# A change to a kernel

A Trainium2 kernel in raw Bass. Each change is traced through the code before it is run; then its result is given, and at the end why.

## The inputs

From the reference program:

~~~python
kernel_name = 'mk_adj_preln_d4_adj_r2_9d6167'
~~~

The reference program's inputs, by name, type and shape:

~~~text
x: float32 [4096, 128]
adj: float32 [4096, 4096]
L0_gnn_t: float32 [1]
L0_gnn_alpha: float32 [1]
L0_gnn_W: float32 [128, 128]
L0_gnn_b: float32 [128]
L1_gnn_ff0_w: float32 [2, 128, 128]
L1_gnn_ff1_w: float32 [2, 128, 128]
L1_gnn_attn_w: float32 [2, 256]
L1_gnn_g1: float32 [128]
L1_gnn_b1: float32 [128]
L1_gnn_g2: float32 [128]
L1_gnn_b2: float32 [128]
L2_gnn_cmt_weight: float32 [4096]
L2_gnn_W: float32 [128, 128]
L2_gnn_a: float32 [256]
~~~

## The kernel

This version passes the check below. Parts that the changes do not touch are left out, as marked.

~~~python
from contextlib import ExitStack
import concourse.bass as bass
from concourse import mybir
P = 128
ALU = mybir.AluOpType
ACT = mybir.ActivationFunctionType
F32 = mybir.dt.float32
U8 = mybir.dt.uint8
AX_X = mybir.AxisListType.X
EPS = 1e-5
class Steps:
    def __init__(self, eng, sem):
# ... lines 13 to 18 left out
    def then(self, ins):
        self.mark(ins)
        self.wait()
    def enter(self, turn, per_turn):
        self.start, self.per_turn, self.extra = self.done, per_turn, turn * per_turn
# ... lines 24 to 26 left out
def graph_layers(nc, x, adj, adj_t, diag, alpha, w0_t, bias0, ff0, ff0_t, ff1_t, attn, g1, b1, g2, b2,
                 w2, w2_t, a2, out, inputs1):
    N, D = x.shape
    T = N // P
    Q = 4
    S = T // Q
    QC = S * P
    DW = D + 1
    PW = D + 4
    HEADS = 2
    BANK = 512
    NB = (S + 2) // 3
    HALF = S // 2
    FIRST = 8
    RING, IDLE, SUMS, MASK = 0, 4, 5, 6
    HOMES = [0, 1, 2, 3, IDLE, MASK + 3, MASK + 4, MASK + 5, MASK + 6, MASK + 7, 0, 1, 2, 3, IDLE, SUMS, MASK + 6, MASK + 7,
             0, 1, 2, 3, IDLE, SUMS, 0, 1, 2, 3, IDLE, SUMS, 0, 1]
    DEEP = 32
    EDGE = (2, 3, 0, 1)
# ... lines 46 to 52 stand in the diff
        def sem(name):
            return ctx.enter_context(nc.semaphore(name))
        mask = sb("mask", [P, T * N], U8)
        X = sb("X", [P, T, D])
        G = sb("G", [P, 2, T, DW])
        ring = sb("ring", [P, 5, QC])
        U = sb("U", [P, S * DW])
        V = sb("V", [P, S, D])
        ident = sb("ident", [P, P])
# ... lines 62 to 66 left out
        stats = sb("stats", [P, S, 6])
        mean = sb("mean", [P, S])
        parts = sb("parts", [P, 3, S])
        var = sb("var", [P, S])
        dev = sb("dev", [P, S])
        scale = sb("scale", [P, S])
# ... lines 73 to 78 left out
        centre = ring[:, 0, 0:P]
        E = [ring[:, i, :] for i in range(EB)]
        spare = ring[:, 4, :]
        w0T = spare[:, 0:D]
# ... lines 83 to 95 left out
        dot_w = [w0T] + [spare[:, o + i * D:o + (i + 1) * D] for i in range(3)]
# ... lines 97 to 102 left out
        U3 = U[:, :].rearrange("p (s d) -> p s d", d=DW)
        flat = U[:, 0:S * D]
        g1c, b1c, g2c, b2c, alphac, restc, top, bigc, wbias, vbias = [cols[:, i:i + 1] for i in range(10)]
        twice, apart, squares = [parts[:, i, :] for i in range(3)]
# ... lines 107 to 109 left out
        hmean = cols[:, 24:25]
        seen = cols[:, 25:26]
        first_top, fall, vfix, wfix = [cols[:, i:i + 1] for i in range(26, 30)]
        warm = {ACT.Sqrt: cols[:, 30:31], ACT.Exp: cols[:, 31:32]}
        acc = ctx.enter_context(nc.psum_tensor("acc", [P, NB, BANK], F32))
        turn = ctx.enter_context(nc.psum_tensor("turn", [P, 2 * BANK], F32))
        mix = ctx.enter_context(nc.psum_tensor("mix", [P, NB, BANK], F32))
        mixed = mix[:, 0:2, :].rearrange("p b c -> p (b c)")
        mixed3 = mixed.rearrange("p (s d) -> p s d", d=D)
        one = mix[:, 2, 0:P]
        U2 = U[:, 0:QC].rearrange("p (c i) -> p c i", c=2)
        acc2 = acc[:, 0:2, :]
        SLOPE = {1: 0.01, 2: 0.01, 3: 0.2}
        rank = {1: score1[:, :, 0], 2: score1[:, :, 1], 3: score2[:, :, 0]}
        row = {1: score1[:, :, 2], 2: score1[:, :, 3], 3: score2[:, :, 1]}
        EARLY = T - S
        early_top = {1: 1, 3: 4}
        late_top = {1: 2, 2: 3, 3: 5}
        kept_rows = {1: 2, 3: 4}
        def idle(g, part):
            return G[:, g, part * S:(part + 1) * S, :].rearrange("p s d -> p (s d)")[:, 0:QC]
# ... lines 131 to 135 left out
        nothing_made = sem("nothing_made")
        x_first, centre_made = sem("x_first"), sem("centre_made")
        xt_kept, x_centred = sem("xt_kept"), sem("x_centred")
        x_loaded = [sem(f"x_loaded{q}") for q in range(Q)]
# ... lines 140 to 149 left out
        f_var, f_dev, f_scale, f_norm = sem("f_var"), sem("f_dev"), sem("f_scale"), sem("f_norm")
        f2_var, f2_dev, f2_scale, f2_in = sem("f2_var"), sem("f2_dev"), sem("f2_scale"), sem("f2_in")
        h_turned, h_wide, h_projected, h_placed = sem("h_turned"), sem("h_wide"), sem("h_projected"), sem("h_placed")
        dots_spread, dots_kept = sem("dots_spread"), sem("dots_kept")
        f_turned, f_wide, f_projected, f_placed = sem("f_turned"), sem("f_wide"), sem("f_projected"), sem("f_placed")
# ... lines 155 to 160 left out
        acc_paused = [sem(f"acc_paused{b}") for b in range(NB - 1)]
# ... lines 162 to 166 left out
        acc_summed = [sem(f"acc_summed{b}") for b in range(NB)]
# ... lines 168 to 220 left out
        def last_in(home, before=T):
# ... lines 222 to 246 left out
        def _(sp):
            def load_x(t, n, loaded):
                sp.dma_start(X[:, t:t + n, :], x[t * P:(t + n) * P, :].rearrange("(s p) d -> p s d", p=P)).then_inc(loaded, 16)
            def layer0(q, some=range(T)):
                L = FIRST
                for k in some:
# ... lines 253 to 265 left out
                    elif 0 < q:
                        if k == L - 1:
                            sp.wait_ge(acc_summed[NB - 1], q)
# ... lines 269 to 272 left out
            def layer3(q):
                for k in range(T):
                    if fixed(q):
                        if k % (DEEP // Q) == 0:
                            sp.wait_ge(e_made, (2 * Q + k // (DEEP // Q) + 1) * T)
                    else:
                        if k == T - 1:
                            sp.wait_ge(acc_summed[1], q + 4 * Q)
                        else:
# ... lines 282 to 289 stand in the diff
            layer0(0, range(2, FIRST))
            load_x(2 * S, S, x_loaded[2])
            layer0(0, range(FIRST, 2 * FIRST))
            load_x(3 * S, S, x_loaded[3])
            layer0(0, range(2 * FIRST, T))
            for q in range(1, Q):
                layer0(q)
# ... lines 297 to 320 left out
            def bring_back(q):
                if q == 0:
                    sp.wait_ge(post_done, 2 * Q)
                else:
                    sp.wait_ge(f_turned, q + Q + 1)
                sp.dma_start(V[:, :, :].rearrange("p s d -> p (s d)"), span(inputs1, q * QC, QC)).then_inc(back, 16)
# ... lines 327 to 350 left out
        def _(pool):
            nc.gpsimd.memset(ident[:, :], 0.0).then_inc(consts_made, 1)
# ... lines 353 to 362 left out
            pool.wait_ge(x_loaded[1], 16)
# ... lines 364 to 366 left out
        def _(pe):
            def products(before, k, lhs, g, done, fix, some=range(S), narrow_after=False):
                for s in some:
# ... lines 370 to 374 left out
                    mm = pe.matmul(acc[:, b, (s % 3) * DW:(s % 3) * DW + DW], lhs[:, s * P:(s + 1) * P], g,
                                   start=(k == 0 and s % 3 == 0), stop=(k == T - 1), skip_group_check=True)
                    if k == T - 1 and (s % 3 == 2 or s == S - 1):
                        mm.then_inc(acc_summed[b], 1)
                    elif s == S - 1:
                        mm.then_inc(done, 1)
                    elif fix and k == EARLY - 1 and s % 3 == 2:
                        mm.then_inc(acc_paused[b], 1)
            def wide_products(before, k, moving, g, used, fix):
                for c in range(2):
# ... lines 385 to 388 left out
                    mm = pe.matmul(acc[:, c, :], g, moving[:, c * BANK:(c + 1) * BANK], start=(k == 0), stop=(k == T - 1),
                                   skip_group_check=True)
                    if k == T - 1:
                        mm.then_inc(acc_summed[c], 1)
                    elif c == 1:
                        mm.then_inc(used, 1)
                    elif fix and k == EARLY - 1:
                        mm.then_inc(acc_paused[0], 1)
            def spread(col, dst):
                return pe.transpose(dst, col.broadcast_to([P, P]), ident[:, :])
            def turn_v():
                for s in range(S):
                    mm = pe.transpose(turn[:, s * P:(s + 1) * P], V[:, s, :], ident[:, :])
                return mm
            def feed(h, p, weights, wide, spreads, posts):
                at = p if h == 0 else Q if h == 1 else p - 2 * Q + 1
                def turned():
                    pe.wait_ge(f_norm, p + 1)
                    wait(pe, rows_kept, spreads)
                    if h == 1:
                        for s in range(S):
                            mm = pe.transpose(turn[:, s * P:(s + 1) * P], G[:, 1, (p - Q) * S + s, 0:P], ident[:, :])
                    else:
                        mm = turn_v()
                    mm.then_inc(f_turned, 1)
                def project():
                    pe.wait_ge(f_wide, at + 1)
                    wait(pe, f_placed, p if h < 3 else p - Q)
                    wait(pe, post_done, posts)
                    for s in range(S):
                        dst = mix[:, 0, s * 4:s * 4 + 4] if h == 1 else mix[:, s // 3, (s % 3) * PW:(s % 3) * PW + wide]
                        mm = pe.matmul(dst, U[:, s * P:(s + 1) * P], weights, start=True, stop=True, skip_group_check=True)
                    mm.then_inc(f_projected, 1)
                return turned, project
            def post1(h, q, spreads, feeds):
                j = q + h * Q
                def sums_back():
# ... lines 426 to 430 left out
                    for s in range(S):
                        mm = pe.matmul(mix[:, s // 3, (s % 3) * DW:(s % 3) * DW + DW], U[:, s * P:(s + 1) * P], back_w[h],
                                       start=True, stop=True, skip_group_check=True)
                    mm.then_inc(rows_back, 1)
# ... lines 435 to 438 left out
                def apply():
                    pe.wait_ge(n_wide, j + 1)
                    pe.wait_ge(f_placed, feeds)
                    for s in range(S):
                        mm = pe.matmul(mixed[:, s * P:(s + 1) * P], U[:, s * P:(s + 1) * P], ff1T[:, h, :],
                                       start=True, stop=True, skip_group_check=True)
                    mm.then_inc(ff_done, 1)
                return (sums_back, apply) if h == 0 else (sums_back, turned, apply)
            def spread_top(i):
                pe.wait_ge(top_placed, i)
                spread(top, one).then_inc(top_spread, 1)
            def spread_rows(m, feeds=0):
                wait(pe, f_wide, feeds)
                pe.wait_ge(rq_ready, m + 1)
                wait(pe, rows_kept, m)
                for s in range(S):
                    mm = spread(rq[:, s:s + 1], turn[:, s * P:(s + 1) * P])
                mm.then_inc(rows_spread, 1)
            def run(h, q, hooks):
                n = q + h * Q
                for k in range(T):
                    if h == 0:
                        pe.wait_ge(*loaded0(q, k))
                        if fixed(q) and q == 0 and k < S:
                            if k < HALF - 1:
                                pe.wait_ge(h_placed, k + 1)
                            elif k <= HALF:
                                pe.wait_ge(f_norm if k < HALF else f_placed, 1)
                        elif fixed(q) and q == 0 and k % S == 0:
                            pe.wait_ge(f_placed, k // S + 1)
                        lhs, used = tile0(q, k), slot_used
                    elif h == 4:
                        pe.wait_ge(*deep(q, k))
                        if fixed(q) and q == 0 and k % S == 0:
                            pe.wait_ge(f_norm, 4 * Q + k // S + 1)
                        lhs, used = stream3[:, k % DEEP, :], deep_used
                    else:
                        pe.wait_ge(e_made, (n - Q) * T + k + 1)
                        if fixed(q) and q == 0 and k % S == 0:
                            if h == 2:
                                pe.wait_ge(f_norm, 2 * Q + k // S + 1)
                            else:
                                pe.wait_ge(g_scaled[k // S], fixes[h])
                        lhs, used = edges(h, q)[k % len(edges(h, q))], e_used
                        if k == 0 and h != 2 and not (fixed(q) and q == 0):
                            pe.wait_ge(fixed_v, fixes[h])
                    fix = fixes[h] if h in fixes and fixed(q) and q == 0 else 0
                    before = None if fixed(n) and n == 0 else taken(h, q - 1) if not (fixed(q) and q == 0) else taken(h - 1, Q - 1)
                    if h in (1, 2, 4):
                        wide_products(before, k, lhs, G[:, h % 2, k, 0:P], used, fix)
                    else:
                        products(before, k, lhs, G[:, h % 2, k, :], used, fix, narrow_after=fixed(n) and n == 3 * Q)
# ... lines 491 to 516 stand in the diff
                for h, raw in enumerate(ff0raw + [w2raw]):
# ... lines 518 to 524 stand in the diff
                for h in range(HEADS):
                    pe.matmul(mix[:, h, 0:D], affine, back_w[h][:, 0:D], start=True, stop=True, skip_group_check=True)
                pe.matmul(mix[:, 2, 0:4], affine, qv[:, 0:4], start=True, stop=True, skip_group_check=True)\
                    .then_inc(back_summed, 1)
            def spread_dots():
                pe.wait_ge(back_placed, 1)
                for c in range(4):
                    mm = spread(qcol[:, c:c + 1], mix[:, 0, c * P:(c + 1) * P])
                mm.then_inc(dots_spread, 1)
            run(0, 1, {3: turn_weights_back, 6: spread_dots})
            for q in range(2, Q - 1):
                run(0, q, {})
            run(0, Q - 1, {23: lambda: spread_top(early_top[1]), 26: lambda: spread_rows(0)})
            def spread_fold():
                pe.wait_ge(fold_made, 1)
                pe.wait_ge(f_placed, 2 * Q)
                for s in range(S):
                    mm = spread(fold[:, s:s + 1], mixed[:, s * P:(s + 1) * P])
                mm.then_inc(fold_spread, 1)
            def turn_rows(h):
                pe.wait_ge(r_made, h)
                pe.transpose(mix[0:T, 2, 0:P], row[h], ident[:, :]).then_inc(rows_turned, 1)
            def stage1(q, more={}):
                m = kept_rows[1]
                if fixed(q) and q == 0:
                    own = feed(1, 2 * Q - 1, qcol, 4, 1, Q)
                    ks = [17, 18, 19, 21, 22, 23, 25]
                    run(1, q, at(ks, own + (lambda: spread_top(late_top[1]), lambda: spread_rows(1), spread_fold,
# ... lines 553 to 590 left out
            def post3(q):
                def sums_back():
                    pe.wait_ge(acc_taken, taken(4, q + 1))
                    for s in range(S - 1):
                        mm = pe.transpose(turn[:, s * P:(s + 1) * P], U[:, s * P:(s + 1) * P], ident[:, :])
                    mm.then_inc(sums_turned, 1)
                def columns():
                    pe.wait_ge(col_summed, q + 1)
                    pe.matmul(mix[:, 2, 0:32], gather, col_part, start=True, stop=True, skip_group_check=True).then_inc(col_gathered, 1)
# ... lines 600 to 604 left out
            for k in range(T):
                pe.wait_ge(*deep(Q - 1, k))
                for c in range(2):
# ... lines 608 to 610 left out
                    mm = pe.matmul(acc[:, c, 0:n], G[:, 0, k, 0:P], stream3[:, k, c * BANK:c * BANK + n], start=(k == 0), stop=(k == T - 1),
                                   skip_group_check=True)
                    if k == T - 1:
                        mm.then_inc(acc_summed[c], 1)
# ... lines 615 to 617 left out
            for k in range(T):
                mm = pe.matmul(acc[:, 2, 0:D], stream3[:, k, (S - 1) * P:S * P], G[:, 0, k, 0:D], start=(k == 0), stop=(k == T - 1),
                               skip_group_check=True)
                if k in hooks:
                    hooks[k]()
            mm.then_inc(last_summed, 1)
        @block.scalar
        def _(act):
            def settle():
                act.copy(seen, ident[:, 0:1])
            def ready(func):
                act.activation(warm[func], ident[:, 0:1], func)
            def normalise(dst, src, mul, add, func, done, n=S):
                for s in range(n):
                    ins = act.activation(dst(s), src(s), func, bias=add(s), scale=mul(s))
# ... lines 633 to 636 left out
            def of_v(s):
                return V[:, s, :]
            def deviation(got, n, done):
                act.wait_ge(got, n)
                act.activation(dev[:, :], var[:, :], ACT.Sqrt).then_inc(done, 1)
            def widen(got, n, done, scale_=None, bias_=None, halves=None):
                act.wait_ge(got, n)
                for c in range(2):
                    src, dst = turn[:, c * BANK:(c + 1) * BANK], U[:, c * BANK:(c + 1) * BANK]
                    if halves is not None:
                        ins = act.activation(dst, src, ACT.Identity, accum_out=hpart[c])
                    elif scale_ is not None:
                        ins = act.activation(dst, src, ACT.Identity, bias=bias_, scale=scale_)
                    else:
# ... lines 651 to 671 stand in the diff
                if h == 2:
                    act.wait_ge(rows_kept, 1)
                    settle()
                    normalise(of_v, of_x, lambda s: blocks(norms[:, 0, :], q, 1, s), lambda s: blocks(norms[:, 1, :], q, 1, s),
                              ACT.Relu, f2_in)
                    act.wait_ge(f2_in, q + Q + 1)
                    act.dma_start(span(inputs1, q * QC, QC), V[:, :, :].rearrange("p s d -> p (s d)")).then_inc(saved, 16)
                    for step in between:
                        step()
                    return
                elif fixed(p) and p == 0:
# ... lines 683 to 690 stand in the diff
                                  ACT.Relu, f_norm)
                        return
                    normalise(of_v, of_x, local(scale), local(shift), ACT.Relu, f2_in if h == 1 else f_norm)
                    if h == 1:
                        deviation(f2_var, q + 1, f2_dev)
                        act.wait_ge(f2_scale, q + 1)
                        normalise(lambda s: blocks(G[:, 1, :, :], q, 1, s)[:, 0, 0:D - 1], lambda s: V[:, s, 0:D - 1],
                                  local(scale), local(shift), ACT.Identity, f_norm)
# ... lines 699 to 701 left out
                if h == 3:
                    wait(act, half_summed, 0 if fixed(q) and q == 0 else q * 1)
                    widen(f_turned, at + 1, f_wide, halves=True)
                else:
                    widen(f_turned, at + 1, f_wide)
                for step in between:
                    step()
                act.wait_ge(f_projected, at + 1)
                if h == 1:
                    act.copy(blocks(score1, q), mix[:, 0, 0:4 * S].rearrange("p (s c) -> p s c", c=4)).then_inc(f_placed, 1)
                    return
                for b in range(NB):
                    c = width(b)
                    got = mix[:, b, 0:c * PW].rearrange("p (s d) -> p s d", d=PW)
                    ins = act.copy(blocks(G[:, h % 2, :, :], q, c, 3 * b)[:, :, 0:D], got[:, :, 0:D])
# ... lines 717 to 719 left out
            def early_exponentials(h):
                s_ = SLOPE[h]
                act.wait_ge(bias_made, early_top[h])
                act.activation(G[:, h % 2, 0:EARLY, D], rank[h][:, 0:EARLY], ACT.Exp, bias=vbias, scale=s_).then_inc(v_made, 1)
                act.activation(rank[h][:, 0:EARLY], rank[h][:, 0:EARLY], ACT.Exp, bias=wbias, scale=1.0 - s_).then_inc(w_made, 1)
                act.wait_ge(rq_shifted, fixes[h])
                act.activation(rq[:, :], rq[:, :], ACT.Exp, scale=-(1.0 - s_)).then_inc(rq_ready, 1)
            def exponentials(h):
# ... lines 728 to 730 left out
                act.activation(v_second if h == 2 else G[:, h % 2, lo:T, D], rank[h][:, lo:T], ACT.Exp, bias=vbias, scale=s_).then_inc(v_made, 1)
                act.activation(rank[h][:, lo:T], rank[h][:, lo:T], ACT.Exp, bias=wbias, scale=1.0 - s_).then_inc(w_made, 1)
                act.wait_ge(row_shifted, h)
                act.activation(row[h], row[h], ACT.Exp, scale=-(1.0 - s_)).then_inc(r_made, 1)
            def late_rows(h):
# ... lines 736 to 741 left out
                act.activation(wfix, fall, ACT.Exp, scale=1.0 - s_).then_inc(fix_made, 1)
                act.wait_ge(rows_spread, kept_rows[h])
                rows_out(late_home[h])
                if h == 1:
                    act.wait_ge(fold_spread, 1)
                    act.copy(U2[:, 0, :], mix[:, 0, :])
                    act.copy(U2[:, 1, :], mix[:, 1, :]).then_inc(fold_kept, 1)
# ... lines 749 to 754 left out
            def put_right(h):
                act.wait_ge(fix_made, fixes[h])
                act.activation(rank[h][:, 0:EARLY], rank[h][:, 0:EARLY], ACT.Copy, scale=wfix).then_inc(fixed_w, 1)
# ... lines 758 to 762 left out
            def rows_columns(m, h, q):
# ... lines 764 to 766 left out
                act.copy(rq[:, :], blocks(row[h], q)).then_inc(rq_ready, 1)
            def rows_out(home):
                act.copy(home[:, 0:BANK], turn[:, 0:BANK])
                act.copy(home[:, BANK:2 * BANK], turn[:, BANK:2 * BANK]).then_inc(rows_kept, 1)
            def keep_turned(h):
                act.wait_ge(rows_turned, h)
                act.copy(turned_rows, mix[0:T, 2, 0:P]).then_inc(rows_ready, 1)
# ... lines 774 to 780 left out
            def second_rows(q):
# ... lines 782 to 786 left out
                act.copy(blocks(G[:, 0, :, :], q)[:, :, D - 1], span(v_second, q * S, S)).then_inc(f_norm, 1)
            def wide_take(n):
                wait(act, post_done, n)
                for c in range(2):
                    act.wait_ge(acc_summed[c], n + 1)
                    act.copy(U2[:, c, :], acc2[:, c, :]).then_inc(acc_taken, 1)
            def take(n, later=True):
                wait(act, post_done, n)
                for b in range(NB):
                    w = width(b) * DW
                    act.wait_ge(acc_summed[b], n + 1 - (2 * Q if later and b == NB - 1 else 0))
                    act.copy(U[:, b * 3 * DW:b * 3 * DW + w], acc[:, b, 0:w]).then_inc(acc_taken, 1)
            def post1(h, q, beside=(), fed=False):
# ... lines 800 to 815 left out
                if h == 0:
                    move_blocks(act, q, (2, 3))
                    act.wait_ge(blocks_moved, 256 * (q + 1))
                    for c in range(2):
                        half = slice(c * BANK, (c + 1) * BANK)
# ... lines 821 to 827 left out
                act.activation(mixed3, mixed3, ACT.Relu).then_inc(exp_made, 1)
                if h == 0:
                    act.wait_ge(elu_made, q + 1)
                    act.activation(V[:, :, :], V[:, :, :], ACT.Copy, bias=-1.0, scale=1.0 / HEADS).then_inc(half_made, 1)
# ... lines 832 to 836 left out
            for q in range(Q):
                if q > 0:
                    act.wait_ge(x_loaded[q], 16)
                feed(0, q, q)
            def post0(q):
                act.wait_ge(f_placed, q + Q)
                settle()
                act.activation(V[:, :, :], blocks(G[:, 0, :, :], q)[:, :, 0:D], ACT.Copy, scale=restc).then_inc(own_made, 1)
# ... lines 845 to 883 left out
            def stage3(q):
# ... lines 885 to 888 left out
                feed(4, q - 1 + 4 * Q, q - 1)
# ... lines 890 to 893 left out
            def store(q):
# ... lines 895 to 897 left out
                act.dma_start(span(out.rearrange("(t p) d -> p t d", p=P), q * S, S), V[:, :, :]).then_inc(stored, 16)
# ... lines 899 to 901 left out
            for c in range(2):
                act.wait_ge(acc_summed[c], 5 * Q)
                n = BANK - c * P
                act.copy(U2[:, c, 0:n], acc[:, c, 0:n]).then_inc(acc_taken, 1)
        @block.vector
        def _(dve):
            st = Steps(dve, dve_step)
            STAGE0, STAGE1, STAGE2, STAGE3 = 23, 6, 12, 7
            V3 = V[:, :, :]
            Uf = U3[:, :, 0:D]
# ... lines 912 to 917 stand in the diff
                        dve.bn_stats(stats[:, s, :], src(s))
                def rest():
# ... lines 920 to 932 stand in the diff
                st.then(dve.reciprocal(scale[:, :], dev[:, :]))
                if keep is not None:
                    i, q = keep
                    st.mark(dve.tensor_copy(blocks(norms[:, i, :], q), scale[:, :]))
                ins = dve.scalar_tensor_tensor(shift[:, :], mean[:, :], -1.0, scale[:, :], ALU.mult, ALU.mult)
                if keep is not None:
                    st.then(ins)
# ... lines 940 to 946 stand in the diff
                def input_ready():
                    if fixed(p) and p == 2 * Q - 1:
                        dve.wait_ge(*all_summed(0, Q - 1))
                        st.mark(dve.memset(G[:, 1, q * S:T, D - 1], 1.0))
                    dve.wait_ge(f2_in, q + 1)
                def dots(c):
                    if c == 0:
                        dve.wait_ge(f_norm, p + 1)
                    else:
                        st.wait()
                    for s in range(S):
                        ins = dve.scalar_tensor_tensor(V[:, s, :], blocks(G[:, 1, :, :], q, 1, s)[:, 0, 0:D], 1.0, dot_w[c],
                                                       ALU.mult, ALU.mult, accum_out=blocks(score1, q, 1, s)[:, 0, c:c + 1])
                    if c == 3:
                        ins.then_inc(f_placed, 1)
                    else:
                        st.mark(ins)
                def second_scales():
                    scales(f2_dev, q + 1, f2_scale, keep=(2, q))
                def halves():
                    dve.wait_ge(f_wide, p - 2 * Q + 2)
                    wait(dve, half_summed, 0 if fixed(q) and q == 0 else q * 1)
                    dve.scalar_tensor_tensor(hmean, hpart[0], hpart[1], hmean, ALU.add, ALU.add).then_inc(half_summed, 1)
                steps = statistics(lambda s: blocks(X, q, 1, s)[:, 0, :], f_var) + [first_scales]
                if h == 1:
                    half, rest = statistics(of_v, f2_var)
                    steps += [lambda: (input_ready(), half()), rest, second_scales]
                if h == 1 and not (fixed(p) and p == 2 * Q - 1):
                    steps += [lambda c=c: dots(c) for c in range(4)]
                if h == 3:
                    steps += [halves]
                return steps
            def of_v(s):
                return V[:, s, :]
            def early_of(h):
# ... lines 982 to 984 left out
                def second():
# ... lines 986 to 991 left out
                    dve.tensor_scalar(rq[:, :], row[h][:, 0:S], first_top, 0.0, ALU.add, ALU.max).then_inc(rq_shifted, 1)
                return [first, second]
            def biases(h, largest):
                dve.tensor_scalar(vbias, largest, -SLOPE[h], None, ALU.mult)
                dve.tensor_scalar(wbias, largest, -(1.0 - SLOPE[h]), None, ALU.mult).then_inc(bias_made, 1)
            def top_of(h):
# ... lines 998 to 1001 left out
                def second():
# ... lines 1003 to 1011 left out
                    if late:
# ... lines 1013 to 1018 left out
                        dve.tensor_tensor(fold, fold, later, ALU.subtract).then_inc(fall_made, 1)
                    dve.tensor_scalar(row[h], row[h], bigc, 0.0, ALU.add, ALU.max).then_inc(row_shifted, 1)
                return [first, second]
            def scale_sums(h):
                if h == 1:
                    dve.wait_ge(fold_kept, 1)
                    for c in range(2):
# ... lines 1026 to 1029 left out
                        dve.tensor_tensor(acc[:, c, :], acc[:, c, :], U2[:, c, :], ALU.mult).then_inc(acc_scaled, 1)
                    return
                dve.wait_ge(fold_made, fixes[h])
                for b in range(NB):
# ... lines 1034 to 1040 left out
                    dve.tensor_tensor(sums, sums, f, ALU.mult).then_inc(acc_scaled, 1)
            def scale_g(h, part):
# ... lines 1043 to 1048 left out
                dve.tensor_tensor(gp[:, :, 0:D], gp[:, :, 0:D], v, ALU.mult).then_inc(g_scaled[part], 1)
            def run(h, q, hooks):
                m = q + (h - 1) * Q
                early = fixed(q) and q == 0 and h in fixes
                slots = edges(h, q)
                L = len(slots)
                if early:
                    dve.wait_ge(rows_kept, kept_rows[h] - 1)
                else:
                    dve.wait_ge(rows_loaded[h, q], 16)
                if early:
                    dve.wait_ge(w_made, early_top[h])
                elif fixed(q) and q == 0:
                    dve.wait_ge(w_made, late_top[h])
                elif h in fixes:
                    dve.wait_ge(fixed_w, fixes[h])
                for k in range(T):
                    if early and k == EARLY:
                        dve.wait_ge(rows_kept, kept_rows[h])
                        dve.wait_ge(w_made, late_top[h])
                    if k >= L:
                        dve.wait_ge(e_used, m * (T - 1) + k - L + 1)
                    elif early and k == SPARE:
                        if h == 1:
                            dve.wait_ge(*read0(Q - 1, (SPARE + 1) * S - 1))
                        else:
                            dve.wait_ge(e_used, (m - 1) * (T - 1) + (SPARE + 1) * S)
                    elif fixed(q) and m == 0:
                        if k == 0:
                            dve.wait_ge(mask_made, Q * T)
                        dve.wait_ge(*read0(Q - 1, last_in(EDGE[k - (k > SPARE)])))
                    else:
                        i = k - (early and k > SPARE)
                        if i < EB - 1:
                            dve.wait_ge(e_used, m * (T - 1) - 2 + i)
                        else:
                            dve.wait_ge(*(all_summed(h - 1, Q - 1) if fixed(q) and q == 0 else all_summed(h, q - 1)))
                    dve.scalar_tensor_tensor(slots[k % L], late_home[h] if early and k >= EARLY else rows_home[h, q], rank[h][:, k:k + 1], span(mask, (q * T + k) * QC, QC),
                                             ALU.max, ALU.mult).then_inc(e_made, 1)
                    if k in hooks:
# ... lines 1089 to 1108 stand in the diff
            def own_feed(q):
                return [lambda: (dve.wait_ge(x_loaded[q], 16), own[q][0]())] + own[q][1:]
            def masks(q, hooks):
                if fixed(q) and q == Q - 1:
                    dve.wait_ge(acc_summed[NB - 1], Q - 1)
                    dve.wait_ge(mask_made, (Q - 1) * T)
                for k in range(T):
                    if last_of(q) and k % (T // FIRST) == 0 and last_in(MASK + k // (T // FIRST)) is not None:
# ... lines 1117 to 1122 left out
            def prepare():
                dve.wait_ge(weights_loaded, 16 * WEIGHTS)
                dve.wait_ge(consts_made, 2)
                dve.tensor_scalar(restc, alphac, -1.0, 1.0, ALU.mult, ALU.add)
                st.mark(dve.tensor_scalar(dsub[:, :], dsub[:, :], 0.0, -1.0, ALU.is_gt, ALU.add))
                dve.wait_ge(qv_summed, 1)
                st.mark(dve.tensor_copy(qv, one[:, 0:6]))
                st.then(dve.tensor_scalar(affine, ident[:, :], ident[:, D - 1:D], g1c, ALU.subtract, ALU.mult))
# ... lines 1131 to 1147 left out
            def post0(q):
# ... lines 1149 to 1156 left out
                def own_part():
                    st.wait()
                    dve.wait_ge(own_made, q + 1)
                    dve.scalar_tensor_tensor(Uf, Uf, alphac, V3, ALU.mult, ALU.add).then_inc(inv_ready, 1)
# ... lines 1161 to 1163 left out
                def add():
# ... lines 1165 to 1167 left out
                def self_loops():
                    dve.wait_ge(mask_made, (q + 1) * T)
                    for s in range(S):
                        ins = dve.tensor_tensor(diagonal(q, s), diagonal(q, s), ident[:, :], ALU.max)
# ... lines 1172 to 1181 left out
            def post1(h, q):
# ... lines 1183 to 1195 left out
                def some(first):
                    for s in range(first, first + HALF):
                        ins = dve.scalar_tensor_tensor(U3[:, s, 0:D], mix[:, s // 3, (s % 3) * DW:(s % 3) * DW + D], inv[:, s:s + 1],
# ... lines 1199 to 1202 left out
                def scal():
                    if h == 0:
                        dve.wait_ge(f_norm, q + 2 * Q + 1)
                    else:
                        dve.wait_ge(f_norm, q + 3 * Q)
                    scales(n_dev, j + 1, n_scale)
                def elu():
                    dve.wait_ge(exp_made, j + 1)
                    ins = dve.scalar_tensor_tensor(V3, V3, 1.0, mixed3, ALU.min, ALU.add)
# ... lines 1212 to 1215 left out
                def add():
                    if h == 0:
                        dve.wait_ge(half_made, q + 1)
                        ins = dve.tensor_tensor(blocks(X, q), blocks(X, q), V3, ALU.add)
                    else:
                        st.wait()
                        ins = dve.scalar_tensor_tensor(blocks(X, q), V3, 1.0 / HEADS, blocks(X, q), ALU.mult, ALU.add)
# ... lines 1223 to 1227 left out
                def pattern(first):
                    for s in range(first, first + HALF):
                        ins = dve.scalar_tensor_tensor(diagonal(q, s), ident[:, :], blocks(dsub, q, 1, s),
# ... lines 1231 to 1234 left out
                def small_turns():
                    dve.wait_ge(n_norm, j + 1)
                    dve.transpose(flat, V[:, :, :].rearrange("p s d -> p (s d)")).then_inc(small_turned, 1)
# ... lines 1238 to 1246 left out
            def scale_norms():
                dve.wait_ge(v_made, late_top[2])
                for i in (2, 3):
                    ins = dve.tensor_tensor(norms[:, i, :], norms[:, i, :], v_second, ALU.mult)
# ... lines 1251 to 1277 left out
            def mean_of_all():
                dve.wait_ge(half_summed, Q)
                dve.tensor_scalar(hmean, hmean, 1.0 / N, None, ALU.mult).then_inc(mean_ready, 1)
# ... lines 1281 to 1287 left out
            def post2(q):
# ... lines 1289 to 1296 left out
                def add():
# ... lines 1298 to 1322 left out
            def post3(q):
# ... lines 1324 to 1326 left out
                def divisors():
                    dve.wait_ge(col_gathered, q + 1)
                    for g in range(4):
                        some = slice(32 * g, 32 * g + 32)
# ... lines 1331 to 1337 left out
                def results(some):
                    for s in range(S)[some]:
                        sums = flat[:, s * P:(s + 1) * P] if q < Q - 1 else acc[:, 2, 0:D] if s == S - 1 else turn[:, s * P:(s + 1) * P]
                        ins = dve.scalar_tensor_tensor(V[:, s, :], sums, inv[:, s:s + 1], blocks(X, q, 1, s)[:, 0, :],
# ... lines 1342 to 1391 left out
~~~

## The check

Each version is built for the chip and then run in the instruction-level simulator with its race detector on. The run must end, and the outputs must be finite and agree with the reference within bounds. A version can fail by a data race, a semaphore race, a deadlock, NaN or inf, wrong values, a read of memory that it has not written, or a refusal by the build. The simulator fills memory that was never written with NaN and refuses most reads of bytes that still belong to an earlier tile.

## Change 1, to the kernel above

~~~diff
--- before.py
+++ after.py
@@ -46,7 +46,8 @@
     EB = len(EDGE)
     SPARE = 2
     WEIGHTS = 15
-    WARM = 7
+    WARM = 4
+    STARTS = (slice(0, 1), slice(1, S // 2), slice(S // 2, S))
     with ExitStack() as ctx:
         def sb(name, shape, dt=F32):
             return ctx.enter_context(nc.sbuf_tensor(name, shape, dt))
@@ -282,8 +283,8 @@
                             sp.wait_ge(deep_used, (q - 1) * (T - 1) + k + 1)
                         sp.wait_ge(tile_added, (q - 1) * (T - 1) + max(k, 1))
                     sp.dma_start(stream3[:, k, :], span(adj[k * P:(k + 1) * P, :], q * QC, QC)).then_inc(deep_loaded[k], 16)
-            load_x(0, S // 2, x_first)
-            load_x(S // 2, S // 2, x_loaded[0])
+            load_x(0, 1, x_first)
+            load_x(1, S - 1, x_loaded[0])
             sp.dma_start(w0T, w0_t).then_inc(w0_loaded, 16)
             layer0(0, range(2))
             load_x(S, S, x_loaded[1])
@@ -491,26 +492,37 @@
                     if k in hooks:
                         hooks[k]()
             pe.wait_ge(nothing_made, 1)
-            for i in range(WARM):
-                pe.matmul(one, V[:, 0, :], V[:, 0, :], start=True, stop=True, skip_group_check=True)
+            def warm_up(n):
+                for i in range(n):
+                    pe.matmul(one, V[:, S - 1, :], V[:, S - 1, :], start=True, stop=True, skip_group_check=True)
+            def turn_x(g):
+                pe.wait_ge(x_loaded[0] if g else x_first, 16)
+                for s in range(S)[STARTS[g]]:
+                    mm = pe.transpose(turn[:, s * P:(s + 1) * P], X[:, s, :], ident[:, :])
+                mm.then_inc(h_turned if g < 2 else f_turned, 1)
+            def centre_x(g):
+                pe.wait_ge(xt_kept, g + 1)
+                some = slice(STARTS[g].start * P, STARTS[g].stop * P)
+                pe.matmul(turn[:, some], centre, U[:, some], start=True, stop=True, skip_group_check=True).then_inc(x_centred, 1)
+            def project_x(g):
+                pe.wait_ge(h_wide if g < 2 else f_wide, g + 1 if g < 2 else 1)
+                for s in range(S)[STARTS[g]]:
+                    mm = pe.matmul(mixed[:, s * P:(s + 1) * P], V[:, s, :], w0T, start=True, stop=True, skip_group_check=True)
+                mm.then_inc(h_projected if g < 2 else f_projected, 1)
+            warm_up(WARM)
             pe.wait_ge(consts_made, 2)
-            for half in range(2):
-                pe.wait_ge(x_loaded[0] if half else x_first, 16)
-                for s in range(half * HALF, (half + 1) * HALF):
-                    mm = pe.transpose(turn[:, s * P:(s + 1) * P], X[:, s, :], ident[:, :])
-                mm.then_inc(f_turned if half else h_turned, 1)
+            turn_x(0)
+            warm_up(1)
             pe.wait_ge(centre_made, 1)
-            for half in range(2):
-                pe.wait_ge(xt_kept, half + 1)
-                pe.matmul(turn[:, half * BANK:(half + 1) * BANK], centre, U[:, half * BANK:(half + 1) * BANK],
-                          start=True, stop=True, skip_group_check=True).then_inc(x_centred, 1)
+            centre_x(0)
+            turn_x(1)
             pe.wait_ge(w0_loaded, 16)
+            project_x(0)
+            turn_x(2)
+            centre_x(1)
+            warm_up(1)
+            project_x(1)
             own = [feed(0, p, w0T, D, 0, 0) for p in range(Q)]
-            for half in range(2):
-                pe.wait_ge(f_wide if half else h_wide, 1)
-                for s in range(half * HALF, (half + 1) * HALF):
-                    mm = pe.matmul(mixed[:, s * P:(s + 1) * P], V[:, s, :], w0T, start=True, stop=True, skip_group_check=True)
-                mm.then_inc(f_projected if half else h_projected, 1)
             def scores_behind_projections():
                 pe.wait_ge(weights_loaded, 16 * WEIGHTS)
                 pe.wait_ge(f_placed, Q)
@@ -518,7 +530,7 @@
                     mm = pe.matmul(one[:, 2 * h:2 * h + 2], raw, attnc[:, 2 * h:2 * h + 2], start=True, stop=True,
                                    skip_group_check=True)
                 mm.then_inc(qv_summed, 1)
-            run(0, 0, {5: own[1][0], 6: own[1][1], 12: own[2][0], 14: own[2][1], 18: own[3][0], 21: own[3][1],
+            run(0, 0, {0: lambda: centre_x(2), 1: lambda: project_x(2), 5: own[1][0], 6: own[1][1], 12: own[2][0], 14: own[2][1], 18: own[3][0], 21: own[3][1],
                        28: scores_behind_projections})
             def turn_weights_back():
                 pe.wait_ge(affine_made, 1)
@@ -651,21 +663,34 @@
                         ins = act.copy(dst, src)
                 ins.then_inc(done, 1)
             def first_rows():
-                for half in range(2):
-                    act.wait_ge(f_turned if half else h_turned, 1)
-                    act.copy(U[:, half * BANK:(half + 1) * BANK], turn[:, half * BANK:(half + 1) * BANK]).then_inc(xt_kept, 1)
-                for half in range(2):
-                    act.wait_ge(x_centred, half + 1)
-                    act.activation(V[:, half * HALF:(half + 1) * HALF, :], turn[:, half * BANK:(half + 1) * BANK]
-                                   .rearrange("p (s d) -> p s d", d=D), ACT.Relu).then_inc(f_wide if half else h_wide, 1)
-                    if half == 0:
-                        deviation(f_var, 1, f_dev)
-                act.wait_ge(h_projected, 1)
-                act.wait_ge(f_scale, 1)
-                settle()
-                for s in range(HALF):
-                    act.activation(G[:, 0, s, 0:D], mixed3[:, s, :], ACT.Copy, scale=scale[:, s:s + 1])\
-                        .then_inc(h_placed if s < HALF - 1 else f_norm, 1)
+                def columns(g):
+                    return slice(STARTS[g].start * P, STARTS[g].stop * P)
+                def keep_turned_x(g):
+                    act.wait_ge(h_turned if g < 2 else f_turned, g + 1 if g < 2 else 1)
+                    act.copy(U[:, columns(g)], turn[:, columns(g)]).then_inc(xt_kept, 1)
+                def keep_centred_x(g):
+                    act.wait_ge(x_centred, g + 1)
+                    act.activation(V[:, STARTS[g], :], turn[:, columns(g)].rearrange("p (s d) -> p s d", d=D), ACT.Relu)\
+                        .then_inc(h_wide if g < 2 else f_wide, 1)
+                def place(g):
+                    act.wait_ge(h_projected, g + 1)
+                    act.wait_ge(f_scale, 2 if g else 1)
+                    settle()
+                    for s in range(S)[STARTS[g]]:
+                        act.activation(G[:, 0, s, 0:D], mixed3[:, s, :], ACT.Copy, scale=scale[:, s:s + 1])\
+                            .then_inc(h_placed if s < HALF - 1 else f_norm, 1)
+                keep_turned_x(0)
+                keep_centred_x(0)
+                act.wait_ge(f_var, 1)
+                act.activation(dev[:, 0:1], var[:, 0:1], ACT.Sqrt).then_inc(f_dev, 1)
+                keep_turned_x(1)
+                place(0)
+                keep_centred_x(1)
+                act.wait_ge(f_var, 2)
+                act.activation(dev[:, 1:], var[:, 1:], ACT.Sqrt).then_inc(f_dev, 1)
+                keep_turned_x(2)
+                place(1)
+                keep_centred_x(2)
             def feed(h, p, q, between=()):
                 def of_x(s):
                     return blocks(X, q, 1, s)[:, 0, :]
@@ -683,8 +708,8 @@
                     first_rows()
                     return
                 else:
-                    deviation(f_var, p - Q + 1 if h > 2 else p + 1, f_dev)
-                    act.wait_ge(f_scale, p - Q + 1 if h > 2 else p + 1)
+                    deviation(f_var, p - Q + 2 if h > 2 else p + 2, f_dev)
+                    act.wait_ge(f_scale, p - Q + 2 if h > 2 else p + 2)
                     settle()
                     if h == 4:
                         normalise(lambda s: blocks(G[:, 0, :, :], q, 1, s)[:, 0, 0:D], of_x, local(scale), local(shift),
@@ -912,6 +937,16 @@
             Ud = U3[:, :, D]
             def wide(t):
                 return t[:, :].unsqueeze(2).broadcast_to([P, S, D])
+            def moments(made, some=slice(0, S)):
+                def of(t):
+                    return t[:, some]
+                dve.tensor_tensor(of(twice), stats[:, some, 1], stats[:, some, 4], ALU.add)
+                dve.tensor_tensor(of(apart), stats[:, some, 1], stats[:, some, 4], ALU.subtract)
+                st.then(dve.tensor_tensor(of(squares), stats[:, some, 2], stats[:, some, 5], ALU.add))
+                dve.tensor_scalar(of(mean), of(twice), 0.5, None, ALU.mult)
+                dve.tensor_tensor(of(apart), of(apart), of(apart), ALU.mult)
+                st.then(dve.tensor_scalar(of(squares), of(squares), 1.0 / D, EPS, ALU.mult, ALU.add))
+                dve.scalar_tensor_tensor(of(var), of(apart), 0.25, of(squares), ALU.mult, ALU.add).then_inc(made, 1)
             def statistics(src, made):
                 def half():
                     for s in range(S // 2):
@@ -920,13 +955,7 @@
                     for s in range(S // 2, S):
                         ins = dve.bn_stats(stats[:, s, :], src(s))
                     st.then(ins)
-                    dve.tensor_tensor(twice, stats[:, :, 1], stats[:, :, 4], ALU.add)
-                    dve.tensor_tensor(apart, stats[:, :, 1], stats[:, :, 4], ALU.subtract)
-                    st.then(dve.tensor_tensor(squares, stats[:, :, 2], stats[:, :, 5], ALU.add))
-                    dve.tensor_scalar(mean[:, :], twice, 0.5, None, ALU.mult)
-                    dve.tensor_tensor(apart, apart, apart, ALU.mult)
-                    st.then(dve.tensor_scalar(squares, squares, 1.0 / D, EPS, ALU.mult, ALU.add))
-                    dve.scalar_tensor_tensor(var[:, :], apart, 0.25, squares, ALU.mult, ALU.add).then_inc(made, 1)
+                    moments(made)
                 return [half, rest]
             def scales(got, n, done, keep=None):
                 dve.wait_ge(got, n)
@@ -940,7 +969,7 @@
                     ins = dve.tensor_copy(blocks(norms[:, i + 1, :], q), shift[:, :])
                 ins.then_inc(done, 1)
             def feed(h, p, q):
-                c = p - Q + 1 if h > 2 else p + 1
+                c = p - Q + 2 if h > 2 else p + 2
                 def first_scales():
                     wait(dve, f_norm, p)
                     scales(f_dev, c, f_scale, keep=(0, q) if h == 1 else None)
@@ -1089,20 +1118,27 @@
                         hooks[k]()
             def diagonal(q, s):
                 return span(mask, q * ((T + S) * QC) + s * (QC + P), P)
-            dve.memset(V[:, 0, :], 0.0).then_inc(nothing_made, 1)
+            dve.memset(V[:, S - 1, :], 0.0).then_inc(nothing_made, 1)
             for i in range(2):
                 dve.memset(G[:, i, :, D], 1.0)
             dve.memset(G[:, 1, :, D - 1], 1.0)
             st.mark(dve.memset(hmean, 0.0))
-            own = [feed(0, p, p) for p in range(Q)]
+            own = {p: feed(0, p, p) for p in range(1, Q)}
             dve.wait_ge(consts_made, 2)
             dve.tensor_scalar(centre, ident[:, :], 1.0 / D, None, ALU.subtract).then_inc(centre_made, 1)
             dve.wait_ge(x_first, 16)
-            own[0][0]()
+            st.then(dve.bn_stats(stats[:, 0, :], X[:, 0, :]))
+            moments(f_var, slice(0, 1))
+            dve.wait_ge(f_dev, 1)
+            dve.reciprocal(scale[:, 0:1], dev[:, 0:1]).then_inc(f_scale, 1)
             dve.wait_ge(x_loaded[0], 16)
-            own[0][1]()
-            own[0][2]()
-            dve.wait_ge(f_scale, 1)
+            for s in range(1, S):
+                ins = dve.bn_stats(stats[:, s, :], X[:, s, :])
+            st.then(ins)
+            moments(f_var, slice(1, S))
+            dve.wait_ge(f_dev, 2)
+            dve.reciprocal(scale[:, 1:], dev[:, 1:]).then_inc(f_scale, 1)
+            dve.wait_ge(f_scale, 2)
             dve.wait_ge(f_projected, 1)
             dve.tensor_tensor(G[:, 0, HALF:S, 0:D], mixed3[:, HALF:, :], scale[:, HALF:].unsqueeze(2).broadcast_to([P, HALF, D]),
                               ALU.mult).then_inc(f_placed, 1)
~~~

### Trace

**Step 1, the hunks in order.**
- Constants: WARM goes 7→4, and STARTS is added. HOMES has 32 entries, so T=32, S=8, HALF=4; the groups are blocks 0, 1..3 and 4..7.
- SP: x_first covers block 0 and x_loaded[0] covers blocks 1..7 of X.
- PE: warm_up on V[:,7,:] into `one`; turn_x, centre_x and project_x per group, on `turn` banks 0 and 1 and `mixed` (mix banks 0 and 1). It touches h_turned, xt_kept, x_centred, h_wide, h_projected, f_*.
- run(0,0): hooks at k=0 and k=1.
- ACT: first_rows by group; later f_var and f_scale targets become p+2.
- DVE: `moments` over a slice; statistics calls it; counts shift by one; the prologue is split in two.

**Step 2, loads.** `load_x(0, 1, x_first)` and `load_x(1, S - 1, x_loaded[0])` cover X[:,0] and X[:,1..7]. turn_x(0) and the first bn_stats wait x_first 16. turn_x(1) and the second bn_stats loop wait x_loaded[0] 16. Every read has its load.

**Step 3, warm-ups.** Is V[:,7] written before PE reads it? `dve.memset(V[:, S - 1, :], 0.0).then_inc(nothing_made, 1)` is met by `pe.wait_ge(nothing_made, 1)`. The next writer is keep_centred_x(2), behind x_centred 3, whose matmul follows every warm-up; the Trainium skill's TensorE page says matmuls complete in program order. V[:,0] and V[:,1:4] are disjoint from it. `one` is mix bank 2, which no start-up reader touches.

**Step 4, DVE prologue.** `st.then(bn_stats)` orders stats[:,0]; moments then gives f_var 1. ACT makes dev[:,0:1] and f_dev 1, and DVE's reciprocal gives f_scale 1. The second pass writes columns 1..7 only and gives f_var 2, f_dev 2, f_scale 2. Slices like `stats[:, some, 1]` are [P,1] and [P,7], matching `twice`, `apart` and `squares`. The dropped shift is not needed: place uses only `scale=scale[:, s:s + 1]`, the mean having gone through `centre`. At p=1 the target is p+2=3, the third increment; at p=Q it is Q+2, and for h>2 both engines use p-Q+2. The counts agree.

**Step 5, can the prologue deadlock?** ACT order: turned 0, centred 0, dev 0, turned 1, place 0, centred 1, dev 1.., turned 2, place 1, centred 2. PE order: turn 0, centre 0, turn 1, project 0, turn 2, centre 1, project 1, run.
- place(0) needs h_projected 1, from project_x(0), which needs h_wide 1 from centred 0. Met.
- centre_x(1) needs xt_kept 2, given before place(0). project_x(1) needs h_wide 2, after centre_x(1). Met.
- run k=0 needs h_placed 1, from place(0). Its hook centre_x(2) needs xt_kept 3; turn_x(2) has already signalled f_turned 1.
- k=1 needs h_placed 2, from place(1) with h_projected 2 and f_scale 2. Its hook project_x(2) needs f_wide 1, from centred 2.
- k=3 needs f_norm 1 (s=3 in place(1)); k=4 needs f_placed 1, from DVE after f_projected 1.
There is no cycle.

**Step 6, mix banks.** Before, each half was exactly one bank. Now groups 0 and 1 share bank 0, columns 0..127 and 128..511. Does project_x(1) write mix bank 0 while place(0) reads it? project_x(1) waits h_wide 2, from keep_centred_x(1), queued on ACT after place(0). The skill calls ScalarE's queue strict FIFO, so that pair is separated. project_x(2) writes bank 1 while place(1) reads bank 0. DVE reads bank 1 only after f_projected.

**Step 7, turn banks.** The same question applies to bank 0 of `turn`. After centre_x(0), ending in `.then_inc(x_centred, 1)`, PE runs turn_x(1). Its only wait is `pe.wait_ge(x_loaded[0] if g else x_first, 16)`, after which it writes turn[:,128:512] in bank 0, all partitions.
ACT meanwhile runs keep_centred_x(0): `act.wait_ge(x_centred, g + 1)` with g=0, then `act.activation(V[:, STARTS[g], :], turn[:, columns(g)]...` reads turn[:,0:128], again bank 0, all four quadrants.
Could another wait order them? Before turn_x(1) PE has waited on ACT only through xt_kept 1, given by keep_turned_x(0) before the read in question. h_wide 1, which signals that read's end, is first waited on in project_x(0), after turn_x(1). x_loaded[0] comes from a DMA that depends on none of this. Nor must the read finish before the transposes: both are released once centre_x(0) is done and the data has landed.

**Step 8, does disjoint addressing save it?** The skill's PSUM page has a TensorE write and a ScalarE read in one bank × quadrant collide even at disjoint columns, and asks for a guard by bank. The removed code did both transpose halves before centring, and its half-1 work used bank 1, so this pair is new. A late x_loaded[0] may keep the two apart in time, but supplies no order.

**Step 9, other turn pairs.** keep_turned_x(0) ends before centre_x(0) through xt_kept 1. centre_x(1) waits xt_kept 2, after centred 0. keep_turned_x(1) and keep_centred_x(1) read bank 0 while PE touches turn bank 1 or mix. centre_x(2) waits xt_kept 3 and the bank 1 reader waits x_centred 3. own[1][0] at k=5 waits f_norm 2, after all of it.

**Step 10, lifetime of `centre`.** centre_x(2) now reads ring[:,0,0:P] after the first product. The lines placing the first quarter's tiles are left out, so no fault is claimed.

**Step 11, weighing.** Counts, initialisation and shapes hold, and no cycle appears. The one open place is turn bank 0: turn_x(1)'s write against keep_centred_x(0)'s read, with no semaphore between them. A check by order should report it as a PSUM bank conflict early in the run; only a check by simulated overlap, with the larger X load arriving late, would let it through. The forecast is a data race.

Verdict before the run: it fails with a data race (chance of passing: 27 in 100).

### Result

The version failed with a data race.

~~~text
PsumBankConflict: PSUM bank conflict (core 0): Activation READ(turn) and the earlier PE WRITE(turn) both use PSUM bank 3, partitions 0-31, and nothing orders them: the earlier instruction is PE instruction #10 and engine Activation is only synchronized with PE instructions through #7.
Prior Instruction I-873 :  PE Matmult out=[dt.float32@turn_set+384:[[1024, 128], [1, 128]]] in=[dt.float32@ident_set:[[128, 128], [1, 128]], dt.float32@X_set+384:[[4096, 128], [1, 128]]] start_tensor_calc=True stop_tensor_calc=True is_transpose=True tile_size=(128, 128) tile_position=(0, 0)  update:S[h_turned]++1
Current Instruction I-4625 : ACT Activation wait:S[x_centred]>=1 out=[dt.float32@V_set:[[1024, 128], [1, 128]]] in=[dt.float32@turn_set:[[1024, 128], [1, 128]], 0, 1, 0] func=ActivationFunctionType.Relu  update:S[h_wide]++1
~~~

## Trying a fix

Step 7 found it: PE #7 is `centre_x(0)`; #10, the block 3 transpose at turn+384, ends `turn_x(1)`; I-4625 is `keep_centred_x(0)`, waiting only x_centred 1. PE must wait h_wide 1 before `turn_x(1)`; the other printed bank pairs are ordered.

~~~diff
--- before.py
+++ after.py
@@ -516,4 +516,5 @@
             pe.wait_ge(centre_made, 1)
             centre_x(0)
+            pe.wait_ge(h_wide, 1)
             turn_x(1)
             pe.wait_ge(w0_loaded, 16)
~~~

The read's own completion now releases the transposes of blocks 1 to 3. On ACT the increment of h_wide to 1 precedes the wait for h_turned 2, so no cycle forms, and no count changes. The later wait in `project_x(0)` becomes redundant. What remains is a hidden fault: the life of `centre` in the ring, or a left-out line that relies on an old count. A pass is likely. Chance of passing: 83 in 100.

The patched version passed the check.

The pass confirms that the wait for `h_wide` 1 orders the read before the transposes; the patched version was not run on a chip. The patch cures the fault. It gives up the overlap of `turn_x(1)` with `keep_centred_x(0)`, and leaves the uneven groups and warm-ups as they were. "PE must wait h_wide 1" holds only while groups 0 and 1 share a bank. The forecast's doubt about `centre` rested on left-out lines; the check found no fault there.

## Why change 1 failed

The deciding rule comes from the message and the Trainium skill's PSUM page: accesses by two engines to one bank and quadrant need ordering, even at disjoint columns. Before the change each half filled one bank, and both halves were turned before any centring. That page measured errors and wrong reads when such accesses overlap, so a run on a chip could end with an error or with wrong values; whether the two overlap in this kernel was not tested.

The trace in hindsight. The forecast was right. Step 7 decided it, by finding that nothing PE waits on before `turn_x(1)` follows the read in `keep_centred_x(0)`; step 8 supplied the bank rule despite disjoint columns. Both hold. Step 11 left open whether the check goes by order or by simulated overlap; "nothing orders them" settles that for this case. No run showed a second fault.

To carry over. When a bank-aligned split of start-up work is made uneven and its stages are interleaved, list for each PSUM bank and quadrant the accesses of TensorE, ScalarE and VectorE, and find what orders each pair from two different engines, even where the columns are disjoint or both accesses are reads.
